# A change to a kernel

A Trainium2 kernel in raw Bass. Each change is traced through the code before it is run; then its result is given, and at the end why.

## The inputs

From the reference program:

~~~python
kernel_name = 'mk_macaron_d1_jaxref_r8_591c04'
~~~

The reference program's inputs, by name, type and shape:

~~~text
L0_attn_x: float32 [4, 512, 128]
L0_attn_Wa: float32 [128, 16]
L0_attn_ba: float32 [16]
L0_attn_We: float32 [128, 16]
L0_attn_be: float32 [16]
L0_attn_Wi: float32 [128, 128]
L0_attn_Wo: float32 [128, 128]
L0_attn_Wv: float32 [128, 128]
L0_attn_Wout: float32 [128, 128]
L0_attn_chi: float32 [16]
L0_attn_beta_p: float32 [16]
L0_attn_iv_p: float32 [16]
L0_attn_ov_p: float32 [16]
L0_ffn_gate_w: float32 [128, 8]
L0_ffn_Wg: float32 [8, 128, 256]
L0_ffn_Wu: float32 [8, 128, 256]
L0_ffn_Wd: float32 [8, 256, 128]
~~~

## The kernel

This version passes the check below. Parts that the changes do not touch are left out, as marked.

~~~python
import math
from contextlib import ExitStack
import concourse.bass as bass
from concourse import mybir
P = 128
F32 = mybir.dt.float32
F32R = mybir.dt.float32r
F16 = mybir.dt.float16
BF16 = mybir.dt.bfloat16
U32 = mybir.dt.uint32
I32 = mybir.dt.int32
ALU = mybir.AluOpType
ACT = mybir.ActivationFunctionType
AX = mybir.AxisListType
LOWEST = -3.0e38
LN_EPS = 1e-5
SUM_EPS = 1e-8
class Steps:
    def __init__(self, eng, sem, turn=0, per=0):
        self.eng, self.sem, self.before, self.n, self.per = eng, sem, turn * per, 0, per
    def did(self, ins):
        self.n += 1
        ins.then_inc(self.sem, 1)
    def settle(self):
        self.eng.wait_ge(self.sem, self.before + self.n)
    def end_turn(self):
        assert self.n == self.per, (self.n, self.per)
def macaron_block(nc, x_in, Wa, ba, We, be, Wi, Wo, Wv, Wout, chi, beta_p, iv_p, ov_p, gate_w, Wg, Wu, Wd, out):
    B, S, D = x_in.shape
    H = Wa.shape[1]
    DH = D // H
    E, _, I = Wg.shape
    K = max(1, int(S / E * 2))
    C = S // P
    CL = C // 2
    T = B * C
    BE = B * E
    MI = I // P
    G = 4
    HG = H // G
    PARTS = 4
    ROWS = PARTS * DH
    TILE = P // 2
    MAX_ROW = TILE - 1
    PAIRS = HG // 2
    VW = 32
    SCORE_SCALE = 1.0 / math.sqrt(DH)
    assert D == P and K == P and S == 512 and DH == 8 and H == 16 and MI == 2 and E == 8 and BE == 32
    with ExitStack() as ctx:
        def sb(name, shape, dt=F32):
            return ctx.enter_context(nc.sbuf_tensor(name, shape, dt))
        def sem(name):
            return ctx.enter_context(nc.semaphore(name))
        ident = sb("ident", [P, P])
        zeros = sb("zeros", [P, S], F16)
        token_row = sb("token_row", [P, S])
        ones_row = sb("ones_row", [1, 64])
        slot_row = sb("slot_row", [P, K], F16)
        earlier = sb("earlier", [P, P], F16)
# ... lines 60 to 116 left out
        picked = stacks[:].rearrange("p n g q s -> p n (g q s)").rearrange("p n (e b s) -> p n e b s", e=E, b=B)
        place = sb("place", [P, 2, B, S], F32R)
        v_ext = sb("v_ext", [P, G, C, HG, VW])
        neg_max = sb("neg_max", [P, G, HG, C])
# ... lines 121 to 132 left out
        silu = heads_out
        wy_hi = part_hi[:].rearrange("p u q (b d) -> p u (q b) d", d=D)[:, :, 0:B]
        wy_lo = part_hi[:].rearrange("p u q (b d) -> p u (q b) d", d=D)[:, :, B:2 * B]
        moeT = combined[:].rearrange("p (b c) d -> p b (c d)", b=B)
# ... lines 137 to 139 left out
        parts_dram = nc.dram_tensor("parts_dram", [2, B, H, DH, PARTS, S], F32, kind="Internal").ap()
        k_rows_dram = nc.dram_tensor("k_rows_dram", [TILE - ROWS, G * PAIRS * S], F32, kind="Internal").ap()
        ps = ctx.enter_context(nc.psum_tensor("ps", [P, 8, 512], F32))
# ... lines 143 to 152 left out
        def by(n, name):
            return [sem(f"{name}{i}") for i in range(n)]
# ... lines 155 to 198 left out
        RING = 3
# ... lines 200 to 203 left out
        MAX_UNITS = HG * C
        EXP_UNITS = C * HG
        STACK_DMAS = 2 * 2 * 16
        def ring_bank(step, u):
            return (MAX_UNITS * step + u) % RING
        def max_unit(u):
            return u // HG, (u + 1) % HG
        def ring_wait(n, step, u, first_step):
            return n * MAX_UNITS + (u + 1 + (RING - 1 if step == first_step and u == 0 else 0))
        TURN_BANK, OUT_BANK = (0, 0, 0, 6), (1, 1, 1, 5)
        HEADS_AT, TURN_AT = 3, 4
        NORM_AT = 9
        def after(i, o, per, more=0):
            return i * (2 * per) + (per * o + more)
        EH = E // 2
        WARM_UP = 8
        def pick_banks(b, hf):
            if hf == 0:
                return ((2, 3), (4, 5), (6, 7))[b % 3]
            return ((2, 3), (0, 7))[b % 2]
        block = ctx.enter_context(nc.Block())
        @block.sync
        def _(sp):
# ... lines 227 to 232 left out
            def load_expert(l, e, u):
                sp.dma_start(w_gu[:, u:u + 1, 0, :], Wg.rearrange("e d i -> d e i")[:, bass.ds(e, 1), :]).then_inc(expert_loaded[l][u], 16)
                sp.dma_start(w_gu[:, u:u + 1, 1, :], Wu.rearrange("e d i -> d e i")[:, bass.ds(e, 1), :]).then_inc(expert_loaded[l][u], 16)
                sp.dma_start(wd_sb[:, u:u + 1], Wd.rearrange("e (m p) d -> p e m d", p=P)[:, bass.ds(e, 1)]).then_inc(expert_loaded[l][u], 16)
# ... lines 237 to 244 left out
            quarter_rows = k_rows_dram.rearrange("r (q n t) -> (r q) n t", q=4, t=S // 2)
            sp.dma_start(quarter_rows, zeros[:].bitcast(F32).unsqueeze(1).broadcast_to([P, 4, S // 2])).then_inc(k_rows_stored, 16)
            sp.wait_ge(k_rows_stored, 16)
            sp.wait_ge(ones_row_made, 1)
            sp.dma_start(k_rows_dram[TILE - ROWS - 1:TILE - ROWS].rearrange("r (a t) -> r a t", t=64),
                         ones_row[:].unsqueeze(1).broadcast_to([1, G * PAIRS * S // 64, 64])).then_inc(k_rows_stored, 16)
            def load_experts(l):
                with sp.Fori(1, E // 2) as i:
                    for u in range(2):
                        sp.wait_ge(down_done[l], 2 * i + (u - 1))
                        load_expert(l, 2 * i + u, u)
            load_experts(0)
            def store_parts(b):
                for half, (parts, ready, stored) in enumerate(((part_hi, qk_hi_ready, hi_stored), (part_lo, qk_lo_ready, lo_stored))):
                    for qk in range(2):
                        blocks = parts_dram[qk, b].rearrange("h d (m n) t -> m n (h d) t", m=2)
                        sp.wait_ge(ready, 2 * b + qk + 1)
                        twice = blocks[half] if qk == 0 else blocks[:, half]
                        sp.dma_start(twice.rearrange("n r t -> r n t"),
                                     parts[:, b % 2, qk, :].bitcast(F32).unsqueeze(1).broadcast_to([P, 2, S])).then_inc(stored[b % 2][qk], 16)
            def load_stacks(b, g):
                for qk, stack in enumerate((q_stack, k_stack)):
                    rows = parts_dram[qk].rearrange("b (g pp jj) d a t -> g jj b (d a) pp t", g=G, pp=PAIRS)
                    for jj in range(2):
                        sp.dma_start(stack[TILE * jj:TILE * jj + ROWS, g].bitcast(F32),
                                     rows[g, jj, bass.ds(b, 1)].squeeze(0)).then_inc(stacks_loaded[g], 16)
            def load_max_rows(n, g):
                sp.wait_ge(max_rows_ready, n + 1)
                for jj in range(2):
                    row = q_stack[TILE * jj + MAX_ROW:TILE * jj + TILE, g]
                    sp.dma_start(row.bitcast(F32).rearrange("r pp (c t) -> r (pp c) t", c=C),
                                 max_rows[2 * C * jj:2 * C * (jj + 1), g % 2, :].bitcast(F32)).then_inc(max_rows_loaded[g], 16)
# ... lines 277 to 293 left out
            for u in range(2):
                for qk in range(2):
                    sp.wait_ge(hi_stored[u][qk], 16 * B // 2)
                    sp.wait_ge(lo_stored[u][qk], 16 * B // 2)
            with sp.Fori(0, B - 1) as b:
                for step in range(1, G + 1):
                    n = b * G + step
# ... lines 301 to 314 left out
        def _(pool):
# ... lines 316 to 331 left out
            nc.gpsimd.iota(row_i[:, 0:1], pattern=[[0, 1]], base=0, channel_multiplier=1).then_inc(consts_made, 1)
            nc.gpsimd.memset(zeros[:], 0.0).then_inc(consts_made, 1)
            nc.gpsimd.iota(facts[:, :, :, :, 0], pattern=[[0, C], [0, BE]], base=0, channel_multiplier=1,
                           allow_small_or_imprecise_dtypes=True).then_inc(consts_made, 1)
            nc.gpsimd.iota(facts[:, :, :, :, 1], pattern=[[P, C], [0, BE]], base=0, channel_multiplier=0,
                           allow_small_or_imprecise_dtypes=True).then_inc(consts_made, 1)
            def attention_constants():
                nc.gpsimd.memset(bias_row[:, 0:D], 0.0).then_inc(pool_consts, 1)
                nc.gpsimd.memset(v_ext[:], 0.0).then_inc(pool_consts, 1)
                pool.wait_ge(pool_consts, 4)
                nc.gpsimd.memset(v_ext[:, :, :, :, DH + 1:DH + 2], 1.0).then_inc(attention_consts, 1)
            def halves(l):
                pool.wait_ge(xn_ready[2 * l], T)
                for b in range(B):
                    t = slice(b * C, (b + 1) * C)
                    nc.gpsimd.tensor_copy(xn_hi[:, t], xn[:, t]).then_inc(pool_halves[l], 1)
                    pool.wait_ge(pool_halves[l], b + 1)
                    nc.gpsimd.tensor_tensor(xn_lo[:, t], xn[:, t], xn_hi[:, t], ALU.subtract).then_inc(halves_ready[l], 1)
# ... lines 350 to 367 left out
            def split_weights(l):
                def split(i, o):
                    u = o % 2
                    pool.wait_ge(w_hi_ready[l], after(i, o, 1, 1))
                    nc.gpsimd.tensor_tensor(w_lo[:, u].rearrange("p k i -> p (k i)"), w_gu[:, u].rearrange("p k i -> p (k i)"),
                                            w_hi[:, u].rearrange("p k i -> p (k i)").bitcast(F32), ALU.subtract).then_inc(w_lo_ready[l], 1)
                split(0, 0)
                split(0, 1)
                with pool.Fori(0, E // 2 - 1) as i:
                    for o in (2, 3):
                        split(i, o)
# ... lines 379 to 388 left out
            def extend_values(b):
                for g in range(G):
                    if not isinstance(b, int):
                        pool.wait_ge(probs_used, b * (C * G) + (C * (g - G) + 2 * C))
                    heads = slice(g * HG, (g + 1) * HG)
                    ex = expression[:, bass.ds(b * C, C), heads].unsqueeze(3)
                    v = vae[:, bass.ds(b * C, C), g * HG * DH:(g + 1) * HG * DH].rearrange("p c (j d) -> p c j d", d=DH)
                    nc.gpsimd.tensor_tensor(v_ext[:, g, :, :, 0:DH], v, ex.broadcast_to([P, C, HG, DH]), ALU.mult).then_inc(values_ready, 1)
                    nc.gpsimd.tensor_copy(v_ext[:, g, :, :, DH:DH + 1], ex).then_inc(values_ready, 1)
            extend_values(0)
            pool.wait_ge(gates_ready, 2)
            with pool.Fori(1, B) as b:
                extend_values(b)
            halves(1)
# ... lines 403 to 405 left out
        def _(act):
            def root(n, b):
                t = slice(b * C, (b + 1) * C)
                act.wait_ge(var_ready[n], C * (b + 1))
                nc.scalar.activation(std[:, t], mean_var[:, t, 1], ACT.Sqrt, bias=norm_eps[:]).then_inc(std_ready[n], 1)
            def copy_xnT(n, b):
                act.wait_ge(xn_turned[n], b + 1)
                nc.scalar.copy(xnT[:, b, :], ps[:, b, :]).then_inc(xnT_ready[n], 1)
            def squashed_params():
                act.wait_ge(params_loaded, 16 * 4)
                nc.scalar.activation(hp[:, 0:3], head_params[:, 0:3], ACT.Exp, scale=-1.0).then_inc(act_rot, 1)
                nc.scalar.activation(hp[:, 3:4], head_params[:, 3:4], ACT.Tanh).then_inc(act_rot, 1)
            def rotation_sines():
                act.wait_ge(rot_ready, 1)
                nc.scalar.activation(hp[:, 10:12], hp[:, 8:10], ACT.Sin).then_inc(act_rot, 1)
            def round_weights(l, i, o):
                u = o % 2
                act.wait_ge(expert_loaded[l][u], 48 * i + 48 * (o // 2) + 48)
                if o > 1:
                    act.wait_ge(gate_up_done[l], after(i, o, 2 * MI, -2 * MI))
                nc.scalar.copy(w_hi[:, u].rearrange("p k i -> p (k i)"), w_gu[:, u].rearrange("p k i -> p (k i)")).then_inc(w_hi_ready[l], 1)
            def route(l):
                act.wait_ge(shifted_ready[l], 1)
                nc.scalar.activation(expo[:], shifted[:], ACT.Exp).then_inc(exp_ready[l], 1)
                if l == 0:
                    rotation_sines()
                round_weights(l, 0, 0)
                round_weights(l, 0, 1)
                for b in range(B):
                    copy_picked(l, b, 0)
            def copy_picked(l, b, hf):
                act.wait_ge(gathered[l], B * hf + b + 1)
                for bank, picked in zip(pick_banks(b, hf), (picked_hi, picked_lo)):
                    nc.scalar.copy(picked[:, EH * hf:EH * hf + EH, b, :],
                                   ps[:, bank, :].rearrange("p (e s) -> p e s", e=EH)).then_inc(picked_ready[l], 1)
            def experts(l):
                def silus(i, o):
                    for m in range(MI):
                        act.wait_ge(gate_up_done[l], after(i, o, 2 * MI, 2 * m + 1))
                        act.wait_ge(hidden_ready[l], after(i, o, MI, m + 1))
                        nc.scalar.activation(silu[:, m, :], ps[:, 4 + 2 * m, :], ACT.Silu).then_inc(silu_ready[l], 1)
                def copy_down(i, o):
                    act.wait_ge(down_done[l], after(i, o, 1, 1))
                    nc.scalar.copy(down_out[:], ps[:, 6, :]).then_inc(down_copied[l], 1)
# ... lines 450 to 459 left out
                round_weights(l, 0, 3)
                with act.Fori(1, E // 2 - 1) as i:
                    for o in (1, 2):
                        copy_down(i, o - 1)
# ... lines 464 to 484 left out
            def copy_qk_hi(b):
                for qk in range(2):
                    act.wait_ge(qk_projected, 2 * b + qk + 1)
                    if b >= 2:
                        act.wait_ge(hi_stored[b % 2][qk], 16 * (b // 2))
                    nc.scalar.copy(part_hi[:, b % 2, qk, :], ps[:, 4 + qk, :]).then_inc(qk_hi_ready, 1)
            def copy_max_rows(n, slot):
                act.wait_ge(max_turned, n + 1)
                nc.scalar.copy(max_rows[:, slot, :], ps[0:HG * C, 7, 0:P]).then_inc(max_rows_ready, 1)
# ... lines 494 to 508 left out
            def copy_heads(n, slot):
                act.wait_ge(probs_used, n * C + 2 * C)
                act.wait_ge(heads_turned, n + 1)
                nc.scalar.copy(heads_out[:, slot, :], ps[:, 6, :]).then_inc(heads_copied, 1)
            def attend(b, step, has_before, has_next):
                n, g = b * G + step, step % G
                for u in range(EXP_UNITS):
                    act.wait_ge(scores_ready, n * EXP_UNITS + (u + 2))
                    if u % HG == 0:
                        act.wait_ge(probs_used, n * C + (u // HG + 1))
                    nc.scalar.activation(probs[:, u // HG, u % HG, :], ps[:, RING + ring_bank(step, u), :],
                                         ACT.Exp, scale=SCORE_SCALE).then_inc(probs_ready, 1)
                    if u == 2 and has_next:
                        copy_max_rows(n + 1, (g + 1) % 2)
                    if u == HEADS_AT and has_before:
                        copy_heads(n - 1, (g - 1) % 2)
            attend(0, 0, False, True)
            with act.Fori(0, B - 1) as b:
                for step in range(1, G + 1):
                    attend(b, step, True, True)
# ... lines 529 to 544 left out
        def _(dve):
            def norm_stats(n, b, steps):
                tiles = range(b * C, (b + 1) * C)
                for t in tiles:
                    steps.did(nc.vector.bn_stats(out=stats[:, t, :], in_=x[:, t, :]))
                steps.settle()
                for t in tiles:
                    nc.vector.bn_aggr(out=mean_var[:, t, :], in_=stats[:, t, :]).then_inc(var_ready[n], 1)
            def norm_apply(n, b, steps):
                t0 = slice(b * C, (b + 1) * C)
                dve.wait_ge(std_ready[n], b + 1)
                steps.did(nc.vector.reciprocal(rstd[:, t0], std[:, t0]))
                steps.settle()
                for t in range(b * C, (b + 1) * C):
                    nc.vector.tensor_scalar(xn[:, t, :], x[:, t, :], mean_var[:, t, 0:1], rstd[:, t:t + 1],
                                            ALU.subtract, ALU.mult).then_inc(xn_ready[n], 1)
# ... lines 561 to 650 left out
            def make_picks(l, b, hf):
                at, of_slots = slice(EH * hf, EH * hf + EH), slice(b * E + EH * hf, b * E + EH * hf + EH)
                for c in range(C):
                    nc.vector.tensor_tensor(pick[:, b, c, at], slot_row[:].unsqueeze(1).broadcast_to([P, EH, K]),
                                            slot[:, c, of_slots].unsqueeze(2).broadcast_to([P, EH, K]),
                                            ALU.is_equal).then_inc(pick_ready[l], 1)
            def read_facts(l, hf):
                dve.wait_ge(facts_gathered[l], hf + 1)
                by_slot = ps[:, 1, 0:5 * BE].rearrange("p (b e w) -> p b e w", b=B, w=5)
                at = slice(EH * hf, EH * hf + EH)
                nc.vector.tensor_reduce(indexT[:, :, at], by_slot[:, :, at, 0:2], AX.X, ALU.add).then_inc(slot_facts_ready[l], 1)
                nc.vector.tensor_reduce(gateT[:, :, at], by_slot[:, :, at, 2:5], AX.X, ALU.add).then_inc(slot_facts_ready[l], 1)
            def experts(l):
                def make_place(i, o):
                    u = o % 2
                    dve.wait_ge(scatter_done[l], after(i, o, 1, 1))
                    for b in range(B):
                        nc.vector.tensor_scalar(place[:, u, b, :], token_row[:], indexT[:, b, bass.ds(2 * i + o, 1)], None,
                                                ALU.is_equal).then_inc(place_ready[l], 1)
                def gate_times_up(i, o):
                    u = o % 2
                    for m in range(MI):
                        dve.wait_ge(silu_ready[l], after(i, o, MI, m + 1))
                        dve.wait_ge(gate_up_done[l], after(i, o, 2 * MI, 2 * m + 2))
                        nc.vector.tensor_tensor(hidden[:, u, m, :], silu[:, m, :], ps[:, 5 - m, :], ALU.mult).then_inc(hidden_ready[l], 1)
                def weigh(i, o, before=True):
                    u = o % 2
                    dve.wait_ge(down_turned[l], after(i, o, 1, 1))
                    if before:
                        dve.wait_ge(scatter_ready[l], after(i, o, 2))
                    nc.vector.tensor_tensor(weighted[:], ps[:, 7, :].rearrange("p (b d) -> p b d", b=B),
                                            gateT[:, :, bass.ds(2 * i + o, 1)].broadcast_to([P, B, D]), ALU.mult).then_inc(weighted_ready[l], 1)
                    dve.wait_ge(weighted_ready[l], after(i, o, 1, 2))
                    dve.wait_ge(scatter_done[l], after(i, o, 1, 1))
                    nc.vector.tensor_copy(wy_hi[:, u], weighted[:]).then_inc(scatter_ready[l], 1)
                    dve.wait_ge(scatter_ready[l], after(i, o, 2, 1))
                    nc.vector.tensor_tensor(wy_lo[:, u], weighted[:], wy_hi[:, u].bitcast(F32), ALU.subtract).then_inc(scatter_ready[l], 1)
                make_picks(l, 0, 1)
                read_facts(l, 0)
# ... lines 690 to 696 left out
                read_facts(l, 1)
                weigh(0, 0, before=False)
                make_place(0, 1)
                with dve.Fori(0, E // 2 - 1) as i:
                    for o in (2, 3):
                        gate_times_up(i, o)
# ... lines 703 to 705 left out
            def add_moe(l, b):
                dve.wait_ge(moe_turned[l], b + 1)
                xs = x[:, b * C:(b + 1) * C, :].rearrange("p c d -> p (c d)")
                nc.vector.tensor_tensor(xs, xs, ps[:, 4 + b, :], ALU.add).then_inc(x_added[l], 1)
            def take_max(n, step, u):
                g = step % G
                qt, j = max_unit(u)
                dve.wait_ge(max_scores_ready, n * MAX_UNITS + (u + 1))
                col = 2 * (j % 2) + j // 2
                nc.vector.tensor_reduce(neg_max[:, g, col, qt:qt + 1], ps[:, ring_bank(step, u), :], AX.X, ALU.max, negate=True).then_inc(max_taken, 1)
            def take_maxima(n, units):
                for u in units:
                    take_max(n, n, u)
# ... lines 719 to 721 left out
                norm_stats(0, b, steps)
                if b > 0:
                    norm_apply(0, b - 1, steps)
            norm_apply(0, B - 1, steps)
            rot_steps = Steps(dve, dve_rot)
            rotation_angles(rot_steps)
            route(0)
            experts(0)
            rotation_rows(rot_steps)
            def split_qk_lo(b):
                for qk in range(2):
                    dve.wait_ge(qk_hi_ready, 2 * b + qk + 1)
                    if b >= 2:
                        dve.wait_ge(lo_stored[b % 2][qk], 16 * (b // 2))
                    nc.vector.tensor_tensor(part_lo[:, b % 2, qk, :], ps[:, 4 + qk, :], part_hi[:, b % 2, qk, :].bitcast(F32),
                                            ALU.subtract).then_inc(qk_lo_ready, 1)
            def add_bias(b):
                for w in range(2):
                    n = 2 * b + w
                    dve.wait_ge(vae_projected, n + 1)
                    nc.vector.tensor_tensor(vae[:, 2 * n:2 * n + 2, :], ps[:, 6 + w, 0:2 * (D + 2 * H)].rearrange("p (t f) -> p t f", t=2),
                                            bias_row[:].unsqueeze(1).broadcast_to([P, 2, D + 2 * H]), ALU.add).then_inc(vae_ready, 1)
            steps = Steps(dve, dve_norm[1])
            add_moe(0, 0)
            for b in range(B):
                dve.wait_ge(x_added[0], b + 1)
                norm_stats(1, b, steps)
                if b < B - 1:
                    add_moe(0, b + 1)
                    norm_apply(1, b, steps)
                if b == B - 2:
                    split_qk_lo(0)
            norm_apply(1, B - 1, steps)
            dve.wait_ge(attention_consts, 1)
            add_bias(0)
            split_qk_lo(1)
            add_bias(1)
            split_qk_lo(2)
            add_bias(2)
            take_maxima(0, range(MAX_UNITS))
            split_qk_lo(3)
            take_maxima(1, range(MAX_UNITS // 2))
            add_bias(3)
            take_maxima(1, range(MAX_UNITS // 2, MAX_UNITS))
            dve.wait_ge(gate_one_ready, 1)
            nc.vector.reciprocal(expression[:, 0:C], gate_one[:, 0:C, H:]).then_inc(gates_ready, 1)
            def norm_heads(b, g, steps, between=lambda: None):
                n = b * G + g
                dve.wait_ge(heads_turned, n + 3)
                o = ps[:, 7, :].rearrange("p (c j w) -> p c j w", c=C, j=HG)
                zw = z_weight[:, bass.ds(b * C, C), g * HG:(g + 1) * HG]
                steps.did(nc.vector.tensor_tensor(den_a[:], o[:, :, :, DH + 1], zw, ALU.mult))
                between()
                steps.settle()
                steps.did(nc.vector.tensor_tensor(den_b[:], o[:, :, :, DH], den_a[:], ALU.add))
                between()
                steps.settle()
                steps.did(nc.vector.reciprocal(den_r[:], den_b[:]))
                between()
                steps.settle()
                dst = combined[:, bass.ds(b * C, C), g * HG * DH:(g + 1) * HG * DH].rearrange("p c (j d) -> p c j d", j=HG)
                nc.vector.tensor_tensor(dst, o[:, :, :, 0:DH], den_r[:].unsqueeze(3).broadcast_to([P, C, HG, DH]),
                                        ALU.mult).then_inc(heads_normed, 1)
            def attend(b, step, steps, has_max):
                n = b * G + step
                units = iter(range(MAX_UNITS) if has_max else ())
                def take(count):
                    for _ in range(count):
                        u = next(units, None)
                        if u is not None:
                            take_max(n + 2, step + 2, u)
                take(NORM_AT)
                if isinstance(b, int) and n == 0:
                    nc.vector.reciprocal(expression[:, C:], gate_one[:, C:, H:]).then_inc(gates_ready, 1)
                if step > 0:
                    norm_heads(b, step - 1, steps, lambda: take(1))
                take(MAX_UNITS)
            attend(0, 0, None, True)
            dve.wait_ge(z_weight_ready, 1)
            with dve.Fori(0, B - 1) as b:
                steps = Steps(dve, dve_heads, b, 3 * G)
                for step in range(1, G + 1):
                    attend(b, step, steps, True)
                steps.end_turn()
            def copy_combined(b):
                dve.wait_ge(combined_turned, b + 1)
                nc.vector.tensor_copy(combinedT[:, b, :], ps[:, TURN_BANK[b], :]).then_inc(combinedT_ready, 1)
            def add_attention(b):
                dve.wait_ge(attention_out, b + 1)
                xs = x[:, b * C:(b + 1) * C, :].rearrange("p c d -> p (c d)")
                nc.vector.tensor_tensor(xs, xs, ps[:, OUT_BANK[b], :], ALU.add).then_inc(x_attended, 1)
                dve.wait_ge(x_attended, b + 1)
                norm_stats(2, b, norm_steps)
            steps = Steps(dve, dve_heads, B - 1, 3 * G)
            norm_steps = Steps(dve, dve_norm[2])
            attend(B - 1, 1, steps, True)
            copy_combined(0)
            add_attention(0)
            copy_combined(1)
            norm_heads(B - 1, 1, steps)
            add_attention(1)
            copy_combined(2)
            add_attention(2)
            norm_heads(B - 1, 2, steps)
            norm_apply(2, 0, norm_steps)
            norm_heads(B - 1, 3, steps)
            norm_apply(2, 1, norm_steps)
            add_attention(3)
            norm_apply(2, 2, norm_steps)
            norm_apply(2, 3, norm_steps)
            route(1)
            experts(1)
            for b in range(B):
                add_moe(1, b)
        @block.tensor
        def _(pe):
            def chunk(c):
                return slice(c * P, (c + 1) * P)
            def turn_xn(n, b):
                for c in range(C):
                    pe.wait_ge(xn_ready[n], C * b + c + 1)
                    last = nc.tensor.transpose(ps[:, b, chunk(c)], xn[:, C * b + c, :], ident[:])
                last.then_inc(xn_turned[n], 1)
            def logits(l, b):
                pe.wait_ge(xnT_ready[2 * l], b + 1)
                for c in range(C):
                    col = ((c % CL * 2 + c // CL) * B + b) * E
                    last = nc.tensor.matmul(ps[:, 4, col:col + E], xnT[:, b, chunk(c)], gate_sb[:], start=True, stop=True)
                last.then_inc(logits_ready[l], 1)
            def route(l):
                pe.wait_ge(affinity_ready[l], 1)
                for cl in range(CL):
                    last = nc.tensor.transpose(ps[0:2 * BE, 5, chunk(cl)], affinity[:, cl].rearrange("p h b e -> p (h b e)"), ident[:])
                last.then_inc(affinity_turned[l], 1)
                pe.wait_ge(threshold_ready[l], 1)
                nc.tensor.transpose(ps[:, 6, 0:BE], threshold_row[:], ident[0:BE, 0:BE]).then_inc(threshold_turned[l], 1)
                pe.wait_ge(consts_made, 7)
                pe.wait_ge(marks_ready[l], 4)
                before = ps[:, 0, 0:2 * (C + 1) * BE].rearrange("p (k c r) -> p k c r", k=2, c=C + 1)
                nc.tensor.matmul(before[:, :, 0:1], earlier[:], marks[:, :, 0:1], start=True, stop=True, skip_group_check=True)
                nc.tensor.matmul(before[:, :, 1:C + 1], ones[:], marks[:], start=True, stop=False, skip_group_check=True)
                nc.tensor.matmul(before[:, :, 1:C], earlier[:], marks[:, :, 1:C], start=False, stop=False, skip_group_check=True)
                for lag in range(2, C + 1):
                    last = nc.tensor.matmul(before[:, :, lag:C + 1], ones[:], marks[:, :, 0:C + 1 - lag], start=False, stop=lag == C, skip_group_check=True)
                last.then_inc(marks_counted[l], 1)
                for _ in range(WARM_UP):
                    nc.tensor.matmul(ps[:, 2, :], zeros[:, 0:P], zeros[:], start=True, stop=True)
                pe.wait_ge(facts_ready[l], CL)
                for b in range(B):
                    pe.wait_ge(halves_ready[l], b + 1)
                    gather(l, b, 0)
            def gather(l, b, hf):
                if hf == 0 and b == 3:
                    pe.wait_ge(picked_ready[l], 2)
                if hf == 1:
                    pe.wait_ge(picked_ready[l], 2 * B + 2 * max(b - 1, 0))
                for c in range(C):
                    pe.wait_ge(pick_ready[l], B * C * hf + C * b + c + 1)
                    for bank, half in zip(pick_banks(b, hf), (xn_hi, xn_lo)):
                        last = nc.tensor.matmul(ps[:, bank, :], half[:, C * b + c, :], pick[:, b, c, EH * hf:EH * hf + EH, :],
                                                start=(c == 0), stop=(c == C - 1))
                last.then_inc(gathered[l], 1)
                if hf == 1 and b == 0:
                    pe.wait_ge(slot_facts_ready[l], 2)
                for e in range(EH * hf, EH * hf + EH):
                    col = 5 * (b * E + e)
                    for c in range(C):
                        last = nc.tensor.matmul(ps[:, 1, col:col + 5], pick[:, b, c, e, :], facts[:, c, b, e, :], start=(c == 0), stop=(c == C - 1))
                if b == B - 1:
                    last.then_inc(facts_gathered[l], 1)
            def experts(l):
                pe.wait_ge(picked_ready[l], 2 * B)
                def gate_up(i, o):
                    u = o % 2
                    pe.wait_ge(w_lo_ready[l], after(i, o, 1, 1))
                    tokens_hi, tokens_lo = (a[:, bass.ds(2 * i + o, 1)].rearrange("p e b s -> p (e b s)") for a in (picked_hi, picked_lo))
                    def product(bank, k, cols):
                        nc.tensor.matmul(ps[:, bank, :], w_hi[:, u, k, cols], tokens_hi, start=True, stop=False)
                        nc.tensor.matmul(ps[:, bank, :], w_hi[:, u, k, cols], tokens_lo, start=False, stop=False)
                        nc.tensor.matmul(ps[:, bank, :], w_lo[:, u, k, cols], tokens_hi, start=False, stop=True).then_inc(gate_up_done[l], 1)
                    for m in range(MI):
                        cols = slice(m * P, (m + 1) * P)
                        if m == 1 and o > 0:
                            pe.wait_ge(down_copied[l], after(i, o, 1))
                        product(4 + 2 * m, 0, cols)
                        if m == 1:
                            pe.wait_ge(silu_ready[l], after(i, o, MI, 1))
                        product(5 - m, 1, cols)
                def down(i, o):
                    u = o % 2
                    pe.wait_ge(hidden_ready[l], after(i, o, MI, 2 * MI))
                    for m in range(MI):
                        last = nc.tensor.matmul(ps[:, 6, :], wd_sb[:, u, m, :], hidden[:, u, m, :], start=(m == 0), stop=(m == MI - 1))
                    last.then_inc(down_done[l], 1)
                def turn_down(i, o):
                    pe.wait_ge(down_copied[l], after(i, o, 1, 1))
                    pe.wait_ge(weighted_ready[l], after(i, o, 1, 1))
                    for b in range(B):
                        last = nc.tensor.transpose(ps[:, 7, chunk(b)], down_out[:, chunk(b)], ident[:])
                    last.then_inc(down_turned[l], 1)
                def scatter(i, o, final, batches=range(B)):
                    u = o % 2
                    pe.wait_ge(place_ready[l], after(i, o, B, B))
                    pe.wait_ge(scatter_ready[l], after(i, o, 2, 2))
                    for b in batches:
                        nc.tensor.matmul(ps[:, b, :], wy_hi[:, u, b, :], place[:, u, b, :], start=False, stop=False, skip_group_check=True)
                        last = nc.tensor.matmul(ps[:, b, :], wy_lo[:, u, b, :], place[:, u, b, :], start=False, stop=final, skip_group_check=True)
                        if final:
                            last.then_inc(scattered[l], 1)
                    if not final:
                        last.then_inc(scatter_done[l], 1)
                gate_up(0, 0)
                gather(l, 0, 1)
                down(0, 0)
                gather(l, 1, 1)
                gate_up(0, 1)
                gather(l, 2, 1)
                gather(l, 3, 1)
                pe.wait_ge(slot_facts_ready[l], 4)
                pe.wait_ge(picked_ready[l], 4 * B)
                for b in range(B):
                    nc.tensor.matmul(ps[:, b, :], zeros[:, 0:P], zeros[:], start=True, stop=True)
                turn_down(0, 0)
                with pe.Fori(0, E // 2 - 1) as i:
                    for o in (1, 2):
                        down(i, o)
                        gate_up(i, o + 1)
                        turn_down(i, o)
                        scatter(i, o - 1, False)
                down(0, E - 1)
                turn_down(0, E - 1)
                if l == 0:
                    pe.wait_ge(swap_ready, 2)
                    pe.wait_ge(attn_weights_loaded, 16 * 8)
                    nc.tensor.matmul(ps[:, 5, 0:D], swap_rows[:], wout_sb[:], start=True, stop=True).then_inc(wout_swapped, 1)
                scatter(0, E - 2, False)
                pe.wait_ge(weighted_ready[l], E + 1)
                def turn_moe(b):
                    pe.wait_ge(moeT_ready[l], b + 1)
                    for c in range(C):
                        last = nc.tensor.transpose(ps[:, 4 + b, chunk(c)], moeT[:, b, chunk(c)], ident[:])
                    last.then_inc(moe_turned[l], 1)
                scatter(0, E - 1, True, (0, 1, 2))
                turn_moe(0)
                scatter(0, E - 1, True, (3,))
                for b in range(1, B):
                    if b == 1 and l == 0:
                        pe.wait_ge(rot_ready, 2)
                    turn_moe(b)
            pe.wait_ge(ident_made, 1)
            turn_xn(0, 0)
            pe.wait_ge(gate_loaded, 16)
            turn_xn(0, 1)
            logits(0, 0)
            turn_xn(0, 2)
            logits(0, 1)
            logits(0, 2)
            turn_xn(0, 3)
            logits(0, 3)
            route(0)
            experts(0)
            def project_qk(b):
                pe.wait_ge(xnT_ready[1], b + 1)
                if b == 0:
                    pe.wait_ge(x_added[0], 2)
                for qk, w in enumerate((wi_sb, wo_sb)):
                    if b > 0:
                        pe.wait_ge(qk_lo_ready, 2 * (b - 1) + qk + 1)
                    nc.tensor.matmul(ps[:, 4 + qk, :], w[:], xnT[:, b, :], start=True, stop=True).then_inc(qk_projected, 1)
            def project_vae(b):
                pe.wait_ge(xnT_ready[1], b + 1)
                if b == 0:
                    pe.wait_ge(x_added[0], B)
                for w in range(2):
                    if b > 0:
                        pe.wait_ge(vae_ready, 2 * (b - 1) + w + 1)
                    if b == 3 and w == 1:
                        pe.wait_ge(max_rows_ready, 1)
                    for c in range(2):
                        f = slice(c * (D + 2 * H), (c + 1) * (D + 2 * H))
                        last = nc.tensor.matmul(ps[:, 6 + w, f], xnT[:, b, chunk(2 * w + c)], wvae_sb[:], start=True, stop=True)
                    last.then_inc(vae_projected, 1)
            turn_xn(1, 0)
            project_qk(0)
            turn_xn(1, 1)
            turn_xn(1, 2)
            project_vae(0)
            project_qk(1)
            project_vae(1)
            turn_xn(1, 3)
            project_qk(2)
            project_vae(2)
            def max_scores(n, step, u):
                g = step % G
                qt, j = max_unit(u)
                rows, pp = slice(TILE * (j % 2), TILE * (j % 2) + MAX_ROW), j // 2
                pe.wait_ge(max_taken, ring_wait(n, step, u, 3))
                nc.tensor.matmul(ps[:, ring_bank(step, u), :], q_stack[rows, g, pp, chunk(qt)], k_stack[rows, g, pp, :],
                                 start=True, stop=True).then_inc(max_scores_ready, 1)
            def turn_max(n, g, normed):
                pe.wait_ge(max_taken, n * MAX_UNITS + (MAX_UNITS + RING))
                if normed is not None:
                    pe.wait_ge(heads_normed, normed)
                of_heads = neg_max[:, g].rearrange("p h c -> p (h c)")
                nc.tensor.transpose(ps[0:HG * C, 7, 0:P], of_heads, ident[:]).then_inc(max_turned, 1)
            def scores(n, step, u):
                g, c, j = step % G, u // HG, u % HG
                pe.wait_ge(probs_ready, ring_wait(n, step, u, 1))
                rows, pp = slice(TILE * (j % 2), TILE * (j % 2) + TILE), j // 2
                nc.tensor.matmul(ps[:, RING + ring_bank(step, u), :], k_stack[rows, g, pp, chunk(c)], q_stack[rows, g, pp, :],
                                 start=True, stop=True).then_inc(scores_ready, 1)
            def products(n, g, c):
                pe.wait_ge(probs_ready, n * EXP_UNITS + (HG * c + HG + RING))
                if c == 0:
                    pe.wait_ge(values_ready, 2 * n + 2)
                    pe.wait_ge(heads_copied, n + 1)
                for j in range(HG):
                    last = nc.tensor.matmul(ps[32 * j:32 * j + 32, 6, :], v_ext[:, g, c, j, :], probs[:, c, j, :],
                                            start=(c == 0), stop=(c == C - 1))
                last.then_inc(probs_used, 1)
            def turn_heads(n, g, rows):
                pe.wait_ge(heads_copied, n + 2)
                pe.wait_ge(max_rows_ready, rows)
                pe.wait_ge(heads_normed, n + 1)
                for qt in range(C):
                    last = nc.tensor.transpose(ps[:, 7, chunk(qt)], heads_out[:, g % 2, chunk(qt)], ident[:])
                last.then_inc(heads_turned, 1)
            def attend(b, step, first=False, last_batch=False):
                g, n = step % G, b * G + step
                pe.wait_ge(max_rows_loaded[g], (b + step // G) * 32 + 32)
                has_max = not last_batch or step < 2
                if has_max:
                    pe.wait_ge(stacks_loaded[(g + 2) % G], (b + (step + 2) // G) * STACK_DMAS + STACK_DMAS)
                has_next = not last_batch or step < G - 1
                for k in range(MAX_UNITS // 2):
                    scores(n, step, 2 * k)
                    if has_max:
                        max_scores(n + 2, step + 2, 2 * k)
                    scores(n, step, 2 * k + 1)
                    if has_max:
                        max_scores(n + 2, step + 2, 2 * k + 1)
                    if k == 0 and has_next:
                        turn_max(n + 1, (g + 1) % G, None if first else n)
                    if last_batch and step > 1:
                        done = 2 * (step - 2) + k // 4
                        if k % 4 == 0 and done < B - 1:
                            turn_combined(done)
                        if k % 4 == 2 and done < B - 1:
                            project_out(done)
                    if k == 1 and not first:
                        products(n - 1, (g - 1) % G, C - 1)
                    if k in (3, 5, 7):
                        products(n, g, k // 2 - 1)
                    if not first and k == TURN_AT:
                        turn_heads(n - 1, g - 1, n + (2 if has_next else 1))
            def first_maxima(n, units):
                pe.wait_ge(stacks_loaded[n], STACK_DMAS)
                for u in units:
                    max_scores(n, n, u)
            pe.wait_ge(xnT_ready[1], B)
            pe.wait_ge(k_rows_filled, 32)
            first_maxima(0, range(RING))
            project_qk(3)
            first_maxima(0, range(RING, MAX_UNITS))
            pe.wait_ge(vae_ready, 2 * 3)
            turn_max(0, 0, None)
            first_maxima(1, range(MAX_UNITS // 2))
            project_vae(3)
            first_maxima(1, range(MAX_UNITS // 2, MAX_UNITS))
            pe.wait_ge(vae_ready, 2 * B)
            pe.wait_ge(qk_lo_ready, 2 * B)
            attend(0, 0, first=True)
            with pe.Fori(0, B - 1) as b:
                for step in range(1, G + 1):
                    attend(b, step)
            def turn_combined(b):
                pe.wait_ge(heads_normed, G * (b + 1) + 1)
                if 0 < b < B - 1:
                    pe.wait_ge(combinedT_ready, b)
                for c in range(C):
                    last = nc.tensor.transpose(ps[:, TURN_BANK[b], chunk(c)], combined[:, C * b + c, :], ident[:])
                last.then_inc(combined_turned, 1)
            def project_out(b):
                pe.wait_ge(combinedT_ready, b + 1)
                if 0 < b < B - 1:
                    pe.wait_ge(x_attended, b)
                for c in range(C):
                    last = nc.tensor.matmul(ps[:, OUT_BANK[b], chunk(c)], combinedT[:, b, chunk(c)], w_rot[:], start=True, stop=True)
                last.then_inc(attention_out, 1)
            for step in range(1, G):
                attend(B - 1, step, last_batch=True)
            products(B * G - 1, G - 1, C - 1)
            turn_heads(B * G - 1, G - 1, B * G)
            turn_xn(2, 0)
            turn_combined(3)
            turn_xn(2, 1)
            project_out(3)
            logits(1, 0)
            logits(1, 1)
            turn_xn(2, 2)
            turn_xn(2, 3)
            logits(1, 2)
            logits(1, 3)
            route(1)
            experts(1)
_INS = ["L0_attn_x", "L0_attn_Wa", "L0_attn_ba", "L0_attn_We", "L0_attn_be", "L0_attn_Wi", "L0_attn_Wo", "L0_attn_Wv",
        "L0_attn_Wout", "L0_attn_chi", "L0_attn_beta_p", "L0_attn_iv_p", "L0_attn_ov_p", "L0_ffn_gate_w", "L0_ffn_Wg",
        "L0_ffn_Wu", "L0_ffn_Wd"]
_OUTS = [((4, 512, 128), "float32")]
def kernel(**inputs):
    import numpy as _np
    import concourse.bacc as _bacc
    from concourse import mybir as _mybir
    from concourse.bass_utils import run_bass_kernel_spmd as _run
    nc = _bacc.Bacc("TRN2", target_bir_lowering=False, num_devices=1)
    arrays, args = {}, []
    for name in _INS:
        a = _np.ascontiguousarray(inputs[name])
        arrays[f"in_{name}_dram"] = a
        args.append(nc.dram_tensor(f"in_{name}_dram", a.shape, _mybir.dt.from_np(a.dtype), kind="ExternalInput").ap())
    for i, (shape, dtype) in enumerate(_OUTS):
        dt = _mybir.dt.from_np(_np.dtype(dtype))
        args.append(nc.dram_tensor(f"out_{i}_dram", shape, dt, kind="ExternalOutput").ap())
    macaron_block(nc, *args)
# ... lines 1146 to 1149 left out
~~~

## The check

Each version is built for the chip and then run in the instruction-level simulator with its race detector on. The run must end, and the outputs must be finite and agree with the reference within bounds. A version can fail by a data race, a semaphore race, a deadlock, NaN or inf, wrong values, a read of memory that it has not written, or a refusal by the build. The simulator fills memory that was never written with NaN and refuses most reads of bytes that still belong to an earlier tile.

## Change 1, to the kernel above

~~~diff
--- before.py
+++ after.py
@@ -919,12 +919,12 @@
                     for b in range(B):
                         last = nc.tensor.transpose(ps[:, 7, chunk(b)], down_out[:, chunk(b)], ident[:])
                     last.then_inc(down_turned[l], 1)
-                def scatter(i, o, final, batches=range(B)):
+                def scatter(i, o, final, batches=range(B), first=False):
                     u = o % 2
                     pe.wait_ge(place_ready[l], after(i, o, B, B))
                     pe.wait_ge(scatter_ready[l], after(i, o, 2, 2))
                     for b in batches:
-                        nc.tensor.matmul(ps[:, b, :], wy_hi[:, u, b, :], place[:, u, b, :], start=False, stop=False, skip_group_check=True)
+                        nc.tensor.matmul(ps[:, b, :], wy_hi[:, u, b, :], place[:, u, b, :], start=first, stop=False, skip_group_check=True)
                         last = nc.tensor.matmul(ps[:, b, :], wy_lo[:, u, b, :], place[:, u, b, :], start=False, stop=final, skip_group_check=True)
                         if final:
                             last.then_inc(scattered[l], 1)
@@ -937,12 +937,18 @@
                 gate_up(0, 1)
                 gather(l, 2, 1)
                 gather(l, 3, 1)
+                turn_down(0, 0)
+                down(0, 1)
+                gate_up(0, 2)
+                turn_down(0, 1)
                 pe.wait_ge(slot_facts_ready[l], 4)
                 pe.wait_ge(picked_ready[l], 4 * B)
-                for b in range(B):
-                    nc.tensor.matmul(ps[:, b, :], zeros[:, 0:P], zeros[:], start=True, stop=True)
-                turn_down(0, 0)
-                with pe.Fori(0, E // 2 - 1) as i:
+                scatter(0, 0, False, first=True)
+                down(0, 2)
+                gate_up(0, 3)
+                turn_down(0, 2)
+                scatter(0, 1, False)
+                with pe.Fori(1, E // 2 - 1) as i:
                     for o in (1, 2):
                         down(i, o)
                         gate_up(i, o + 1)
~~~

### Trace

1. Diff, in order.
 - `scatter` gains `first=False`, and its `wy_hi` matmul takes `start=first`. This touches PSUM banks 0–3.
 - The zeroing matmuls `nc.tensor.matmul(ps[:, b, :], zeros[:, 0:P], zeros[:], start=True, stop=True)` on banks 0–3 are removed.
 - `turn_down(0, 0)`, `down(0, 1)`, `gate_up(0, 2)` and `turn_down(0, 1)` now come before the waits `slot_facts_ready >= 4` and `picked_ready >= 4 * B`. They touch banks 7, 6, 4 and 5.
 - `scatter(0, 0, False, first=True)`, `down(0, 2)`, `gate_up(0, 3)`, `turn_down(0, 2)` and `scatter(0, 1, False)` follow the waits.
 - The loop starts at 1 instead of 0.

2. Does `start=first` replace the zeroing correctly? For `scatter(0, 0)` each b in 0..3 issues one matmul over the whole bank: 512 columns, and 128 output partitions because `wy_hi[:, u, b, :]` has D = 128 columns. The Trainium skill's PSUM page says that a first matmul with the start flag clears the written-bits of the bank and overwrites. The `wy_lo` matmul then adds where the bits are set. `scatter(0, 1)` uses `first=False` and adds to the same bank. No two groups share a bank here, so the sums equal zero plus the products. The values of the accumulation are sound.

3. Is the peeled trip complete? The old trip i=0 ran down 1, gate_up 2, turn_down 1, scatter 0, down 2, gate_up 3, turn_down 2, scatter 1. The peeled code runs the same list in the same relative order, and `turn_down(0, 0)` still precedes it. The loop now runs i=1 and i=2. At i=2 it covers down 5, gate_up 6, turn_down 5, scatter 4, then down 6, gate_up 7, turn_down 6, scatter 5. `down(0, E - 1)` and `scatter(0, E - 2, False)` continue at experts 7 and 6. `after(i, o, ...)` is absolute, so peeled calls with i=0 and o=1, 2, 3 give expert numbers 1, 2, 3. No trip is lost or doubled.

4. Do the peeled calls wait for semaphores that can arrive?
 - `down(0, 1)` waits `hidden_ready >= after(0, 1, 2, 4)` = 6. `silus(0, 0)` waits `hidden_ready >= 1` before the first product exists, so that semaphore starts with a credit of 2, and 6 means two experts' hidden tiles.
 - `turn_down(0, 0)` waits `weighted_ready >= 1`. `weigh(0, 0)` waits for 2 right after its own single increment, and the tail waits for `E + 1`, so a credit of 1 is given somewhere. Its line is left out.
 - `turn_down(0, 1)` needs `weighted_ready >= 2`, from `weigh(0, 0)`, which needs `read_facts(l, 1)` and `down_turned >= 1`. Both have been issued by then.
 - `make_place(0, 1)` waits `scatter_done >= 2` before any scatter is over, which again shows a credit given elsewhere.

 No new cycle appears in the printed lines: the waits on `slot_facts_ready` and `picked_ready` depend on gathers issued earlier on TensorE.

5. Which banks had the moved wait protected? `pick_banks(b, 1)` returns `((2, 3), (0, 7))[b % 2]`: b=0 and b=2 use banks 2 and 3, b=1 and b=3 use banks 0 and 7. So `gather(l, 3, 1)` writes banks 0 and 7, and ScalarE's `copy_picked(l, 3, 1)` reads them, bank 7 into `picked_lo`. `picked_ready` counts 2 per copy: 8 for the first half, then 10, 12, 14, 16. The wait for `4 * B` = 16 therefore covers the read of bank 7.

6. Is bank 7 written before that wait now? `turn_down` issues `nc.tensor.transpose(ps[:, 7, chunk(b)], down_out[:, chunk(b)], ident[:])` for b 0..3, the whole of bank 7. Previously `picked_ready >= 16` stood ahead of it. Now the last such wait is in `gather(l, 3, 1)`: `2 * B + 2 * max(b - 1, 0)` = 12, which covers only the copy of b=1. The copies of b=2 and b=3 may be outstanding.

7. Does another wait of `turn_down(0, 0)` order it behind the copy? It waits `down_copied >= after(0, 0, 1, 1)` = 1, from ScalarE's `copy_down(0, 0)`. Could that copy sit behind `copy_picked(l, 3, 1)` on ScalarE's strict queue? `gate_up(0, 1)`, issued before `gather(l, 2, 1)` and `gather(l, 3, 1)`, contains `pe.wait_ge(down_copied[l], after(i, o, 1))` = 1 at m=1. So `down_copied` must reach 1 before the gather for b=3 is issued, while `copy_picked(l, 3, 1)` waits `gathered >= 8` from that gather. `copy_down(0, 0)` thus always precedes that read and proves nothing about it.

8. Could `weighted_ready >= 1` order it? The order of the credit is in left-out lines. The printed `copy_picked` increments only `picked_ready`, so no printed line ties the credit to the read of bank 7. Nothing shown closes the race.

9. How does it look in time? The eighth `gathered` increment is on the last bank matmul of `gather(l, 3, 1)`. After it TensorE runs 16 small facts matmuls of 5 columns, then the four transposes into bank 7. ScalarE must meanwhile finish up to two batches of copies, each of two 512-column reads, bank 7 last. The PSUM page says that a TensorE write and a ScalarE read of one bank and quadrant at once raise a collision, and that reads then mostly return wrong data. Even without overlap in time, the transposes may replace the gathered low halves.

10. Remaining places. `gate_up(0, 2)` writes banks 4, 5 and 6, which the second-half gathers do not use, and it reads `picked_hi`/`picked_lo` for expert 2, from the first half. `experts` waits `picked_ready >= 2 * B` for that. `scatter(0, 0, ..., first=True)` on banks 0–3 still follows the wait for 16. Operands keep their dtypes and shapes. Only bank 7 is exposed.

11. Weighing. The accumulation change and the loop peel hold. `turn_down(0, 0)` writes bank 7 with no printed ordering after ScalarE's read in `copy_picked(l, 3, 1)`. The race detector should meet this first; wrong low halves would be a later consequence. The forecast is a data race on PSUM bank 7, with some doubt left by the unseen credit of `weighted_ready`.

Verdict before the run: it fails with a data race (chance of passing: 7 in 100).

### Result

The version failed with a data race.

~~~text
PsumBankConflict: PSUM bank conflict (core 0): Activation READ(ps) and the earlier PE WRITE(ps) both use PSUM bank 7, partitions 0-31, and nothing orders them: the earlier instruction is PE instruction #271 and engine Activation is only synchronized with PE instructions through #251.
Prior Instruction I-3301 :  PE Matmult out=[dt.float32@ps_set+3968:[[4096, 128], [1, 128]]] in=[dt.float32@ident_set:[[128, 128], [1, 128]], dt.float32@down_out_set+384:[[512, 128], [1, 128]]] start_tensor_calc=True stop_tensor_calc=True is_transpose=True tile_size=(128, 128) tile_position=(0, 0)  update:S[down_turned0]++1
Current Instruction I-658 : ACT TensorCopy out=[dt.float32r@stacks_set+6528:[[8192, 128], [512, 4], [1, 128]]] in=[dt.float32@ps_set+3584:[[4096, 128], [1, 512]]]  update:S[picked_ready0]++1
~~~

## Trying a fix

Steps 5 to 7 found it: I-3301 is the chunk 3 transpose of `turn_down(0, 0)` at `ps_set+3968`, in bank 7; I-658 is `copy_picked(l, 3, 1)` reading bank 7 from `ps_set+3584`. The repair must put `picked_ready[l]` at 16 before that transpose.

~~~diff
--- before.py
+++ after.py
@@ -938,4 +938,5 @@
                 gather(l, 2, 1)
                 gather(l, 3, 1)
+                pe.wait_ge(picked_ready[l], 4 * B)
                 turn_down(0, 0)
                 down(0, 1)
@@ -943,5 +944,4 @@
                 turn_down(0, 1)
                 pe.wait_ge(slot_facts_ready[l], 4)
-                pe.wait_ge(picked_ready[l], 4 * B)
                 scatter(0, 0, False, first=True)
                 down(0, 2)
~~~

The count 16 covers every second-half copy, so bank 7 is free for the transposes and banks 0, 2 and 3 for the later scatter. Bank 1 keeps its wait for `slot_facts_ready`. TensorE's order is the passing kernel's, without the zeroing, and the wait stands where it stood before, so a new deadlock is unlikely. What remains is that `start=first` now opens the sums itself; each opening matmul covers its whole bank. Chance of passing: 93 in 100.

The patched version passed the check.

The run confirms that the patched version passes the check; it was not run on a chip. The patch cures the fault: count 16 covers the last copy out of bank 7. It gives up the early start of `turn_down(0, 0)` and `down(0, 1)` ahead of that count, though the down products touch no bank under copy. They still precede the `slot_facts_ready` wait. Neither hunk was tested alone.

## Why change 1 failed

A PSUM bank may be rewritten, in a quadrant that another engine reads, only by an instruction ordered after that read. The rule comes from the code and the message. In the original kernel `pe.wait_ge(picked_ready[l], 4 * B)` stood ahead of `turn_down(0, 0)`.

A chip could be harmed, depending on timing: by the Trainium skill's PSUM page, a TensorE write meeting a ScalarE read in one bank and quadrant raises an error and mostly corrupts the read.

The trace in hindsight. The forecast was right. Step 6 decided it, with step 5 naming the reader and step 7 correctly ruling out `down_copied` as cover. One slip: step 6 says 12 "covers only the copy of b=1"; 8 + 2 + 2 covers the second-half copies of b=0 and b=1. The outstanding copies, b=2 and b=3, are as stated.

Step 4's initial credits and step 8's `weighted_ready` credit rest on left-out lines. The failing run settles step 8's doubt: ScalarE's read and the transposes are unordered. The patched version keeps `first=True`, the peeled trip and the loop from 1 and passes, which agrees with steps 2 and 3 in the simulator.

To carry over. When a change moves PSUM writes ahead of a wait on an evacuation semaphore, list every bank those writes touch and check that some remaining wait, directly or through a chain of waits, puts them after the last copy out of each one; a wait on an earlier copy by the same engine does not cover a later one.
